# A change to a kernel

A Trainium2 kernel in Tile for eight cores. Each change is traced through the code before it is run; then its result is given, and at the end why.

## The inputs

From the reference program:

~~~python
kernel_name = 'mk_macaron_d1_jaxref_r8_d07b52'
~~~

The reference program's inputs, by name, type and shape, before any split over the cores:

~~~text
L0_attn_x: bfloat16 [4, 1024, 128]
L0_attn_w_qkv: bfloat16 [128, 384]
L0_attn_w_proj: bfloat16 [128, 128]
L0_ffn_router_w: bfloat16 [128, 14]
L0_ffn_rms_w: bfloat16 [14, 128]
L0_ffn_w1: bfloat16 [14, 128, 256]
L0_ffn_w2: bfloat16 [14, 256, 128]
L0_ffn_rms_w_s: bfloat16 [2, 128]
L0_ffn_w1_s: bfloat16 [2, 128, 256]
L0_ffn_w2_s: bfloat16 [2, 256, 128]
~~~

## The kernel

This version passes the check below.

~~~python
import math
import ml_dtypes
import numpy as np
import concourse.bass as bass
from concourse import mybir
from concourse.libnrt import PhysicalAddress, get_dma_mask_from_physical, logical_to_physical_core_id
F32 = mybir.dt.float32
BF16 = mybir.dt.bfloat16
U32 = mybir.dt.uint32
ACT = mybir.ActivationFunctionType
ALU = mybir.AluOpType
AX = mybir.AxisListType
EPS = 1e-5
RMS_EPS = 1.1920929e-07
GATE_EPS = 1e-9
NODE = 128
CHIP = 8
H, DH = 16, 8
SCALE = DH ** -0.5
def input_shard_spec():
    return {"L0_attn_x": (("core_a", "core_b"), None, None)}
def _bf(a):
    return np.asarray(a, np.float32).astype(ml_dtypes.bfloat16)
def _split3(v):
    v = np.asarray(v, np.float64)
    hi = _bf(v).astype(np.float64)
    mid = _bf(v - hi).astype(np.float64)
    lo = _bf(v - hi - mid).astype(np.float64)
    return hi, mid, lo
def _tables():
    slopes = np.array([2.0 ** (-0.5 * (i + 1)) for i in range(H)]) / SCALE
    hi, mid, lo = _split3(slopes)
    kc = np.zeros((2, 128, 8, 2, 64), np.float32)
    qc = np.zeros((2, 128, 512), np.float32)
    mk = np.zeros((2, 128, 64), np.float32)
    sc = np.zeros((128, 8), np.float32)
    u = np.arange(512)
    for par in range(2):
        tok_own = 2 * u + par
        tok_peer = 2 * u + 1 - par
        for r in range(4):
            for s, tok in enumerate((tok_own, tok_peer)):
                t2 = tok.reshape(8, 64)
                for j in range(3):
                    kc[par, 32 * r + 8 + j, :, s, :] = 8 * (t2 // 8)
                    kc[par, 32 * r + 11 + j, :, s, :] = t2 % 8
            for j in range(2):
                qc[par, 32 * r + 14 + j] = 128 * (u // 64) + 64
        w = np.arange(64)
        ktok = np.concatenate([2 * w + par, 2 * w + 1 - par])
        qtok = 2 * w + par
        mk[par] = (ktok[:, None] <= qtok[None, :])
    for g in range(4):
        for r in range(4):
            h = 4 * g + r
            for j in range(2):
                sc[32 * r + 8 + 3 * j, g] = hi[h]
                sc[32 * r + 9 + 3 * j, g] = mid[h]
                sc[32 * r + 10 + 3 * j, g] = lo[h]
                sc[32 * r + 14 + j, 4 + g] = -(hi, mid)[j][h]
    sel = np.zeros((128, 128), np.float32)
    for r in range(4):
        sel[32 * r + 8, 32 * r:32 * r + 32] = 1.0
    return kc.reshape(2, 128, 1024), qc, mk, sc, sel
def kernel(tc, ins, outs):
    nc = tc.nc
    x_in = ins["L0_attn_x"]
    out = outs[0]
    kc_np, qc_np, mk_np, sc_np, sel_np = _tables()
    kc_d = nc.inline_tensor(_bf(kc_np), name="kc_tab")
    qc_d = nc.inline_tensor(_bf(qc_np), name="qc_tab")
    mk_d = nc.inline_tensor(_bf(mk_np), name="mk_tab")
    sc_d = nc.inline_tensor(sc_np, name="sc_tab")
    sel_d = nc.inline_tensor(_bf(sel_np), name="sel_tab")
    idf_d = nc.inline_tensor(np.eye(128, dtype=np.float32), name="idf_tab")
    idb_d = nc.inline_tensor(_bf(np.eye(128)), name="idb_tab")
    misc_np = np.zeros((128, 24), np.float32)
    misc_np[:, 0:14] = np.arange(14)[None, :]
    misc_np[:, 16:18] = -0.5
    misc_np[:, 18:20] = -0.5
    misc_d = nc.inline_tensor(misc_np, name="misc_tab")
    gd = [nc.dram_tensor("gates_dram%d" % s, [14, 256], BF16) for s in range(2)]
    par = nc.sync.partition_id() % 2
    with (
        tc.sbuf_pool(name="const", bufs=1) as cp,
        tc.sbuf_pool(name="big", bufs=1) as bp,
        tc.sbuf_pool(name="work", bufs=2) as wp,
        tc.sbuf_pool(name="abuf", bufs=4) as ap_,
        tc.psum_pool(name="pz", bufs=2) as pz,
        tc.psum_pool(name="pacc", bufs=2) as pacc,
        tc.psum_pool(name="pm", bufs=2) as pm,
    ):
        xt = bp.tile([128, 4, 128], BF16, name="xt")
        xv = x_in[0].rearrange("(t p two) d -> two p t d", two=2, p=128)
        nc.sync.dma_start(xt[:], xv[bass.ds(par, 1)].squeeze(0))
        idf = cp.tile([128, 128], F32, name="idf")
        nc.scalar.dma_start(idf[:], idf_d[:])
        misc = cp.tile([128, 24], F32, name="misc")
        nc.scalar.dma_start(misc[:], misc_d[:])
        rw_b = cp.tile([128, 14], BF16, name="rw_b")
        nc.scalar.dma_start(rw_b[:], ins["L0_ffn_router_w"][:])
        rms_b = cp.tile([16, 128], BF16, name="rms_b")
        nc.sync.dma_start(rms_b[0:2, :], ins["L0_ffn_rms_w_s"][:])
        nc.sync.dma_start(rms_b[2:16, :], ins["L0_ffn_rms_w"][:])
        idb = cp.tile([128, 128], BF16, name="idb")
        nc.sync.dma_start(idb[:], idb_d[:])
        w1 = bp.tile([128, 16, 256], BF16, name="w1")
        w2 = bp.tile([128, 16, 2, 128], BF16, name="w2")
        nc.sync.dma_start(w1[:, 0:2], ins["L0_ffn_w1_s"][:].rearrange("e d f -> d e f"))
        nc.sync.dma_start(w2[:, 0:2], ins["L0_ffn_w2_s"][:].rearrange("e (p c) d -> p e c d", c=2))
        for a, b in ((0, 4), (4, 10), (10, 14)):
            nc.sync.dma_start(w1[:, 2 + a:2 + b], ins["L0_ffn_w1"][a:b].rearrange("e d f -> d e f"))
            nc.sync.dma_start(w2[:, 2 + a:2 + b], ins["L0_ffn_w2"][a:b].rearrange("e (p c) d -> p e c d", c=2))
        wqkv = bp.tile([128, 3, 4, 4, 8], BF16, name="wqkv")
        nc.sync.dma_start(wqkv[:], ins["L0_attn_w_qkv"][:].rearrange("d (t g r k) -> d t g r k", t=3, g=4, r=4))
        wpj = bp.tile([128, 4, 128], BF16, name="wpj")
        nc.gpsimd.memset(wpj[:], 0.0)
        wpv = ins["L0_attn_w_proj"][:].rearrange("(g r k) n -> r k g n", g=4, r=4)
        for r in range(4):
            nc.scalar.dma_start(wpj[32 * r:32 * r + 8], wpv[r])
        kc = bp.tile([128, 2, 512], BF16, name="kc")
        nc.sync.dma_start(kc[:], kc_d[:].rearrange("two p (s n) -> two p s n", s=2)[bass.ds(par, 1)].squeeze(0))
        qc = bp.tile([128, 512], BF16, name="qc")
        nc.sync.dma_start(qc[:], qc_d[:][bass.ds(par, 1)].squeeze(0))
        mk = cp.tile([128, 64], BF16, name="mk")
        nc.sync.dma_start(mk[:], mk_d[:][bass.ds(par, 1)].squeeze(0))
        sc = cp.tile([128, 8], F32, name="sc")
        nc.scalar.dma_start(sc[:], sc_d[:])
        sel = cp.tile([128, 128], BF16, name="sel")
        nc.scalar.dma_start(sel[:], sel_d[:])
        rw32 = cp.tile([128, 14], F32, name="rw32")
        nc.vector.tensor_copy(rw32[:], rw_b[:])
        rmp = pm.tile([128, 16], BF16, name="rmp", tag="m")
        nc.tensor.transpose(rmp[:], rms_b[:], idb[0:16, 0:16])
        rmsT = cp.tile([128, 16], F32, name="rmsT")
        nc.vector.tensor_copy(rmsT[:], rmp[:])
        w1s = bp.tile([128, 16, 256], BF16, name="w1s")
        for e in range(16):
            if e < 4:
                nc.vector.tensor_scalar(w1s[:, e], w1[:, e], rmsT[:, e:e + 1], None, ALU.mult)
            else:
                nc.gpsimd.tensor_scalar(w1s[:, e], w1[:, e], rmsT[:, e:e + 1], None, ALU.mult)
        wqa = bp.tile([128, 2, 4, 4, 32], BF16, name="wqa")
        nc.gpsimd.memset(wqa[:], 0.0)
        for t in range(2):
            nc.gpsimd.tensor_copy(wqa[:, t, :, :, 0:8], wqkv[:, t])
        vaug = bp.tile([128, 8, 16, 32], BF16, name="vaug")
        nc.gpsimd.memset(vaug[:], 1.0)
        hall = bp.tile([128, 2, 4, 2, 64], BF16, name="hall")
        hown = bp.tile([128, 2, 256], BF16, name="hown")
        hpeer = bp.tile([128, 2, 256], BF16, name="hpeer")
        kaug = [bp.tile([128, 2, 512], BF16, name="kaug%d" % g) for g in range(4)]
        qaug = [bp.tile([128, 512], BF16, name="qaug%d" % g) for g in range(4)]
        x1 = bp.tile([128, 4, 128], F32, name="x1")
        x2 = bp.tile([128, 4, 128], F32, name="x2")
        obuf = bp.tile([128, 4, 4, 2, 128], BF16, name="obuf")
        nc.vector.memset(obuf[:], 0.0)
        def ln_stats(src, s):
            mv = wp.tile([128, 2, 2], F32, name="mv")
            for t in range(2):
                st = wp.tile([128, 6], F32, name="st%d" % t)
                nc.vector.bn_stats(st[:], src[:, 2 * s + t])
                nc.vector.bn_aggr(mv[:, t], st[:])
            return mv
        def ffn_norm(src, s):
            mv = ln_stats(src, s)
            ab = wp.tile([128, 2, 2], F32, name="ab")
            nc.vector.tensor_scalar(ab[:, 0], mv[:, :, 1], EPS, None, ALU.add)
            nc.vector.tensor_scalar(ab[:, 1], mv[:, :, 1], 1.0 + RMS_EPS, RMS_EPS * EPS, ALU.mult, ALU.add)
            pw = wp.tile([128, 2, 2], F32, name="pw")
            nc.gpsimd.tensor_tensor(pw[:], ab[:], misc[:, 16:20].rearrange("p (a b) -> p a b", a=2), ALU.pow)
            xs = wp.tile([128, 2, 128], F32, name="xs")
            for t in range(2):
                nc.vector.tensor_scalar(xs[:, t], src[:, 2 * s + t], mv[:, t, 0:1], pw[:, 1, t:t + 1], ALU.subtract, ALU.mult)
            ir = wp.tile([128, 2], F32, name="ir")
            nc.vector.tensor_tensor(ir[:], pw[:, 0], ab[:, 1], ALU.mult)
            nc.vector.tensor_tensor(ir[:], ir[:], pw[:, 1], ALU.mult)
            tp = pm.tile([128, 2, 128], F32, name="tp", tag="m")
            for t in range(2):
                nc.tensor.transpose(tp[:, t], xs[:, t], idf[:])
            h16 = wp.tile([128, 256], BF16, name="h16")
            nc.vector.tensor_copy(h16[:], tp[:])
            h32 = wp.tile([128, 256], F32, name="h32")
            nc.scalar.copy(h32[:], tp[:])
            return h16, h32, ir
        def gates(h32, ir, s):
            lp = pm.tile([128, 2, 14], F32, name="lp", tag="m")
            for t in range(2):
                nc.tensor.matmul(lp[:, t], h32[:, 128 * t:128 * t + 128], rw32[:], start=True, stop=True)
            lg = wp.tile([128, 2, 14], F32, name="lg")
            nc.vector.tensor_tensor(lg[:], lp[:], ir[:].unsqueeze(2).to_broadcast([128, 2, 14]), ALU.mult)
            m8 = wp.tile([128, 2, 8], F32, name="m8")
            i8 = wp.tile([128, 2, 8], U32, name="i8")
            for t in range(2):
                nc.vector.max(m8[:, t], lg[:, t])
                nc.vector.max_index(i8[:, t], m8[:, t], lg[:, t])
            idx = wp.tile([128, 2, 2], F32, name="idx")
            nc.vector.tensor_copy(idx[:], i8[:, :, 0:2])
            ee = wp.tile([128, 2, 2, 14], F32, name="ee")
            d = wp.tile([128, 2, 14], F32, name="d")
            nc.vector.tensor_tensor(d[:], lg[:], m8[:, :, 0:1].to_broadcast([128, 2, 14]), ALU.subtract)
            th = wp.tile([128, 2, 14], F32, name="th")
            nc.scalar.activation(th[:], d[:], ACT.Tanh, scale=0.5)
            nc.vector.tensor_scalar(th[:], th[:], -1.0, 1.0, ALU.mult, ALU.add)
            rc = wp.tile([128, 2, 14], F32, name="rc")
            nc.vector.reciprocal(rc[:], th[:])
            nc.vector.tensor_scalar(ee[:, 0], rc[:], 2.0, -1.0, ALU.mult, ALU.add)
            io = misc[:, 0:14].unsqueeze(1).to_broadcast([128, 2, 14])
            o1 = wp.tile([128, 2, 14], F32, name="o1")
            o2 = wp.tile([128, 2, 14], F32, name="o2")
            nc.vector.tensor_tensor(o1[:], io, idx[:, :, 0:1].to_broadcast([128, 2, 14]), ALU.is_equal)
            nc.vector.tensor_tensor(o2[:], io, idx[:, :, 1:2].to_broadcast([128, 2, 14]), ALU.is_equal)
            nc.vector.tensor_tensor(o1[:], o1[:], o2[:], ALU.add)
            nc.vector.tensor_tensor(ee[:, 1], ee[:, 0], o1[:], ALU.mult)
            sm = wp.tile([128, 2, 2], F32, name="sm")
            nc.vector.tensor_reduce(sm[:], ee[:], AX.X, ALU.add)
            dn = wp.tile([128, 2], F32, name="dn")
            nc.vector.scalar_tensor_tensor(dn[:], sm[:, 0], GATE_EPS, sm[:, 1], ALU.mult, ALU.add)
            nc.vector.reciprocal(dn[:], dn[:])
            gt = wp.tile([128, 2, 14], F32, name="gt")
            nc.vector.tensor_tensor(gt[:], ee[:, 1], dn[:].unsqueeze(2).to_broadcast([128, 2, 14]), ALU.mult)
            gp = pm.tile([14, 2, 128], F32, name="gp", tag="m")
            for t in range(2):
                nc.tensor.transpose(gp[:, t], gt[:, t], idf[:])
            gT = wp.tile([14, 256], BF16, name="gT")
            nc.vector.tensor_copy(gT[:], gp[:])
            nc.sync.dma_start(gd[s][:], gT[:])
            G = wp.tile([128, 14, 256], BF16, name="G")
            nc.sync.dma_start(G[:, 0:6], gd[s][0:6].partition_broadcast(128))
            nc.sync.dma_start(G[:, 6:14], gd[s][6:14].partition_broadcast(128))
            return G
        def ffn(src, s, emit):
            h16, h32, ir = ffn_norm(src, s)
            G = gates(h32, ir, s)
            y = pacc.tile([128, 2, 128], F32, name="y", tag="acc")
            for k in range(8):
                z = pz.tile([128, 2, 2, 256], F32, name="z", tag="z")
                for e in range(2):
                    for c in range(2):
                        nc.tensor.matmul(z[:, e, c], w1s[:, 2 * k + e, c::2], h16[:], start=True, stop=True)
                a = ap_.tile([128, 2, 2, 256], BF16, name="a")
                nc.scalar.activation(a[:], z[:], ACT.Silu)
                if k:
                    a2 = ap_.tile([128, 2, 2, 256], BF16, name="a2")
                    gv = G[:, 2 * k - 2:2 * k].unsqueeze(2).to_broadcast([128, 2, 2, 256])
                    nc.vector.tensor_tensor(a2[:], a[:], gv, ALU.mult)
                    a = a2
                for t in range(2):
                    for e in range(2):
                        for c in range(2):
                            nc.tensor.matmul(
                                y[:, t], a[:, e, c, 128 * t:128 * t + 128], w2[:, 2 * k + e, c],
                                start=(k == 0 and t == 0 and e == 0 and c == 0), stop=(k == 7 and e == 1 and c == 1),
                                skip_group_check=True,
                            )
            emit(y)
        def attn_h(s):
            mv = ln_stats(x1, s)
            va = wp.tile([128, 2], F32, name="va")
            nc.vector.tensor_scalar(va[:], mv[:, :, 1], EPS, None, ALU.add)
            rs = wp.tile([128, 2], F32, name="rs")
            nc.gpsimd.tensor_tensor(rs[:], va[:], misc[:, 16:18], ALU.pow)
            hn = wp.tile([128, 2, 128], BF16, name="hn")
            for t in range(2):
                nc.vector.tensor_scalar(hn[:, t], x1[:, 2 * s + t], mv[:, t, 0:1], rs[:, t:t + 1], ALU.subtract, ALU.mult)
            tp = pm.tile([128, 256], BF16, name="tpb", tag="m")
            for t in range(2):
                nc.tensor.transpose(tp[:, 128 * t:128 * t + 128], hn[:, t], idb[:])
            nc.vector.tensor_copy(hown[:, s], tp[:])
            nc.gpsimd.tensor_copy(hall[:, s, :, 0], hown[:, s].rearrange("p (a n) -> p a n", a=4))
        def phys(logical):
            return logical_to_physical_core_id(logical, 0, trn_type="TRN2")
        def engines(src, dst, n, skip=0):
            free = get_dma_mask_from_physical(src, dst)
            got = [e for e in range(16) if free >> e & 1][skip:skip + n]
            assert len(got) == n, (src, dst, free)
            return sum(1 << e for e in got)
        def send_peer(cc, s):
            for arm in tc.SwitchCoreId([mybir.EngineType.Pool], n=NODE):
                me = arm.pa.phys
                base = arm.logical - arm.logical % CHIP
                peer = phys(base + ((arm.logical % CHIP) ^ 1))
                pa = PhysicalAddress.from_phys(peer)
                cc.remote_dma(
                    hpeer[:, s], hown[:, s], remote_sem=cc.sems[s], pid=pa.pnc, routing_id=pa.rid,
                    dma_engine_mask=engines(me, peer, 8),
                )
            cc.wait_inc(cc.sems[s], 8, acquire=[hpeer[:, s]])
        def send_root(cc, s, fin):
            for arm in tc.SwitchCoreId([mybir.EngineType.Pool], n=NODE):
                me = arm.pa.phys
                rank = arm.logical % CHIP
                root = phys(arm.logical - rank)
                pa = PhysicalAddress.from_phys(root)
                for t in range(2):
                    cc.remote_dma(
                        obuf[:, 2 * s + t, rank // 2, rank % 2], fin[:, t], remote_sem=cc.sems[2 + s], pid=pa.pnc, routing_id=pa.rid,
                        dma_engine_mask=engines(me, root, 4, 4 * t),
                    )
                if rank == 0:
                    cc.wait_inc(cc.sems[2 + s], 64, acquire=[obuf[:, 2 * s:2 * s + 2]])
        def qkv(s):
            nc.vector.tensor_copy(hall[:, s, :, 1], hpeer[:, s].rearrange("p (a n) -> p a n", a=4))
            for g in range(4):
                qp = pm.tile([128, 256], F32, name="qp", tag="m")
                nc.tensor.matmul(qp[:], wqa[:, 0, g].rearrange("d r k -> d (r k)"), hown[:, s], start=True, stop=True)
                nc.vector.scalar_tensor_tensor(qaug[g][:, 256 * s:256 * s + 256], qp[:], sc[:, g:g + 1], qc[:, 256 * s:256 * s + 256], ALU.add, ALU.add)
                kp = pm.tile([128, 512], F32, name="kp", tag="m")
                nc.tensor.matmul(kp[:], wqa[:, 1, g].rearrange("d r k -> d (r k)"), hall[:, s].rearrange("d a b n -> d (a b n)"), start=True, stop=True)
                nc.vector.scalar_tensor_tensor(kaug[g][:, s], kp[:], sc[:, 4 + g:5 + g], kc[:, s], ALU.add, ALU.add)
            vp = pm.tile([128, 4, 128], F32, name="vp", tag="m")
            for b in range(4):
                nc.tensor.matmul(vp[:, b], hall[:, s, b].rearrange("d a n -> d (a n)"), wqkv[:, 2].rearrange("d g r k -> d (g r k)"), start=True, stop=True)
            for b in range(4):
                nc.vector.tensor_copy(vaug[:, 4 * s + b, :, 0:8], vp[:, b].rearrange("p (h k) -> p h k", k=8))
        UNITS = (
            [[(0, 0, 256), (1, 64, 192), (3, 192, 64)], [(2, 128, 128)]],
            [[(0, 0, 256), (1, 0, 256)], [(2, 0, 256), (3, 0, 256)], [(4, 0, 256), (5, 64, 192), (7, 192, 64)], [(6, 128, 128)]],
        )
        def attn(s):
            oT = []
            for g in range(4):
                acc = pacc.tile([128, 256], F32, name="acc", tag="acc")
                nparts = sum(len(u) for u in UNITS[s])
                for rp in range(2):
                    cnt = 0
                    for unit in UNITS[s]:
                        S = pz.tile([128, 2, 512], F32, name="S", tag="z")
                        n = sum(w for _, _, w in unit)
                        for rr in range(2):
                            r = 2 * rp + rr
                            o = 0
                            for kb, q0, w in unit:
                                ks = kaug[g][32 * r:32 * r + 16, kb // 4, 128 * (kb % 4):128 * (kb % 4) + 128]
                                nc.tensor.matmul(
                                    S[:, rr, o:o + w], ks, qaug[g][32 * r:32 * r + 16, 256 * s + q0:256 * s + q0 + w],
                                    start=True, stop=True, tile_position=(32 * r, 0),
                                )
                                o += w
                        P = ap_.tile([128, 2, 512], BF16, name="P")
                        nc.scalar.activation(P[:, :, 0:n], S[:, :, 0:n], ACT.Exp, scale=SCALE)
                        o = 0
                        for kb, q0, w in unit:
                            if 256 * s + q0 == 64 * kb:
                                mb = mk[:].unsqueeze(1).to_broadcast([128, 2, 64])
                                nc.vector.tensor_tensor(P[:, :, o:o + 64], P[:, :, o:o + 64], mb, ALU.mult)
                            o += w
                        o = 0
                        for kb, q0, w in unit:
                            for rr in range(2):
                                r = 2 * rp + rr
                                nc.tensor.matmul(
                                    acc[32 * r:32 * r + 32, q0:q0 + w], vaug[:, kb, 4 * g + r], P[:, rr, o:o + w],
                                    start=(cnt == 0), stop=(cnt == nparts - 1), tile_position=(0, 32 * r), skip_group_check=True,
                                )
                            cnt += 1
                            o += w
                ab = wp.tile([128, 256], BF16, name="accs")
                nc.vector.tensor_copy(ab[:], acc[:])
                R = pm.tile([128, 256], F32, name="R", tag="m")
                nc.tensor.matmul(R[:], sel[:], ab[:], start=True, stop=True)
                rec = wp.tile([128, 256], F32, name="rec")
                nc.vector.reciprocal(rec[:], R[:])
                o_ = wp.tile([128, 256], BF16, name="oT%d" % g)
                nc.vector.tensor_tensor(o_[:], ab[:], rec[:], ALU.mult)
                oT.append(o_)
            for t in range(2):
                pp = pm.tile([128, 128], F32, name="pp", tag="m")
                for g in range(4):
                    nc.tensor.matmul(pp[:], oT[g][:, 128 * t:128 * t + 128], wpj[:, g], start=(g == 0), stop=(g == 3))
                nc.vector.tensor_tensor(x2[:, 2 * s + t], pp[:], x1[:, 2 * s + t], ALU.add)
        with tc.collective(
            replica_groups=[list(range(8))], shared_outs=[hpeer[:], obuf[:]], sems=4,
        ) as cc:
            for s in range(2):
                def emit1(y, s=s):
                    nc.vector.scalar_tensor_tensor(x1[:, 2 * s:2 * s + 2], y[:], 0.5, xt[:, 2 * s:2 * s + 2], ALU.mult, ALU.add)
                ffn(xt, s, emit1)
                attn_h(s)
                send_peer(cc, s)
            for s in range(2):
                qkv(s)
                attn(s)
            for s in range(2):
                fin = wp.tile([128, 2, 128], BF16, name="fin")
                def emit2(y, s=s, fin=fin):
                    nc.vector.scalar_tensor_tensor(fin[:], y[:], 0.5, x2[:, 2 * s:2 * s + 2], ALU.mult, ALU.add)
                ffn(x2, s, emit2)
                send_root(cc, s, fin)
        ov = out[:].rearrange("b (t p q) d -> p t b (q d)", t=4, q=2)
        for t in range(4):
            nc.sync.dma_start(ov[:, t], obuf[:, t].rearrange("p b q d -> p b (q d)"))
~~~

## The check

Each version is built for the chip and then run in the instruction-level simulator with its race detector on. The run must end, and the outputs must be finite and agree with the reference within bounds. A version can fail by a data race, a semaphore race, a deadlock, NaN or inf, wrong values, a read of memory that it has not written, or a refusal by the build. The simulator fills memory that was never written with NaN and refuses most reads of bytes that still belong to an earlier tile. Tile gives a tile its slot at its first write; tiles of one tag take their slots in the order in which the code first writes them, while other ready work may be reordered; a deadlock over slots is found when the kernel is built.

## Change 1, to the kernel above

~~~diff
--- before.py
+++ after.py
@@ -58,34 +58,31 @@
                 sc[32 * r + 9 + 3 * j, g] = mid[h]
                 sc[32 * r + 10 + 3 * j, g] = lo[h]
                 sc[32 * r + 14 + j, 4 + g] = -(hi, mid)[j][h]
-    sel = np.zeros((128, 128), np.float32)
-    for r in range(4):
-        sel[32 * r + 8, 32 * r:32 * r + 32] = 1.0
-    return kc.reshape(2, 128, 1024), qc, mk, sc, sel
+    return kc.reshape(2, 128, 1024), qc, mk, sc
 def kernel(tc, ins, outs):
     nc = tc.nc
     x_in = ins["L0_attn_x"]
     out = outs[0]
-    kc_np, qc_np, mk_np, sc_np, sel_np = _tables()
+    kc_np, qc_np, mk_np, sc_np = _tables()
     kc_d = nc.inline_tensor(_bf(kc_np), name="kc_tab")
     qc_d = nc.inline_tensor(_bf(qc_np), name="qc_tab")
     mk_d = nc.inline_tensor(_bf(mk_np), name="mk_tab")
     sc_d = nc.inline_tensor(sc_np, name="sc_tab")
-    sel_d = nc.inline_tensor(_bf(sel_np), name="sel_tab")
     idf_d = nc.inline_tensor(np.eye(128, dtype=np.float32), name="idf_tab")
     idb_d = nc.inline_tensor(_bf(np.eye(128)), name="idb_tab")
     misc_np = np.zeros((128, 24), np.float32)
     misc_np[:, 0:14] = np.arange(14)[None, :]
-    misc_np[:, 16:18] = -0.5
-    misc_np[:, 18:20] = -0.5
+    misc_np[:, 16:20] = -0.5
     misc_d = nc.inline_tensor(misc_np, name="misc_tab")
-    gd = [nc.dram_tensor("gates_dram%d" % s, [14, 256], BF16) for s in range(2)]
+    gd = [nc.dram_tensor("gates_dram%d" % s, [14, 256], BF16) for s in range(4)]
     par = nc.sync.partition_id() % 2
     with (
         tc.sbuf_pool(name="const", bufs=1) as cp,
         tc.sbuf_pool(name="big", bufs=1) as bp,
         tc.sbuf_pool(name="work", bufs=2) as wp,
-        tc.sbuf_pool(name="abuf", bufs=4) as ap_,
+        tc.sbuf_pool(name="abuf", bufs=12) as ap_,
+        tc.sbuf_pool(name="gbuf", bufs=4) as gp_,
+        tc.sbuf_pool(name="pbuf", bufs=6) as pp_,
         tc.psum_pool(name="pz", bufs=2) as pz,
         tc.psum_pool(name="pacc", bufs=2) as pacc,
         tc.psum_pool(name="pm", bufs=2) as pm,
@@ -93,31 +90,30 @@
         xt = bp.tile([128, 4, 128], BF16, name="xt")
         xv = x_in[0].rearrange("(t p two) d -> two p t d", two=2, p=128)
         nc.sync.dma_start(xt[:], xv[bass.ds(par, 1)].squeeze(0))
+        rms_b = cp.tile([16, 128], BF16, name="rms_b")
+        nc.scalar.dma_start(rms_b[0:2, :], ins["L0_ffn_rms_w_s"][:])
+        nc.scalar.dma_start(rms_b[2:16, :], ins["L0_ffn_rms_w"][:])
+        idb = cp.tile([128, 128], BF16, name="idb")
+        nc.scalar.dma_start(idb[:], idb_d[:])
+        w1 = bp.tile([128, 16, 256], BF16, name="w1")
+        w2 = bp.tile([128, 16, 2, 128], BF16, name="w2")
+        nc.scalar.dma_start(w1[:, 0:2], ins["L0_ffn_w1_s"][:].rearrange("e d f -> d e f"))
+        misc = cp.tile([128, 24], F32, name="misc")
+        nc.scalar.dma_start(misc[:], misc_d[:])
         idf = cp.tile([128, 128], F32, name="idf")
         nc.scalar.dma_start(idf[:], idf_d[:])
-        misc = cp.tile([128, 24], F32, name="misc")
-        nc.scalar.dma_start(misc[:], misc_d[:])
+        nc.sync.dma_start(w1[:, 2:6], ins["L0_ffn_w1"][0:4].rearrange("e d f -> d e f"))
         rw_b = cp.tile([128, 14], BF16, name="rw_b")
         nc.scalar.dma_start(rw_b[:], ins["L0_ffn_router_w"][:])
-        rms_b = cp.tile([16, 128], BF16, name="rms_b")
-        nc.sync.dma_start(rms_b[0:2, :], ins["L0_ffn_rms_w_s"][:])
-        nc.sync.dma_start(rms_b[2:16, :], ins["L0_ffn_rms_w"][:])
-        idb = cp.tile([128, 128], BF16, name="idb")
-        nc.sync.dma_start(idb[:], idb_d[:])
-        w1 = bp.tile([128, 16, 256], BF16, name="w1")
-        w2 = bp.tile([128, 16, 2, 128], BF16, name="w2")
-        nc.sync.dma_start(w1[:, 0:2], ins["L0_ffn_w1_s"][:].rearrange("e d f -> d e f"))
-        nc.sync.dma_start(w2[:, 0:2], ins["L0_ffn_w2_s"][:].rearrange("e (p c) d -> p e c d", c=2))
+        nc.scalar.dma_start(w2[:, 0:2], ins["L0_ffn_w2_s"][:].rearrange("e (p c) d -> p e c d", c=2))
+        for a, b in ((4, 10), (10, 14)):
+            nc.sync.dma_start(w1[:, 2 + a:2 + b], ins["L0_ffn_w1"][a:b].rearrange("e d f -> d e f"))
         for a, b in ((0, 4), (4, 10), (10, 14)):
-            nc.sync.dma_start(w1[:, 2 + a:2 + b], ins["L0_ffn_w1"][a:b].rearrange("e d f -> d e f"))
             nc.sync.dma_start(w2[:, 2 + a:2 + b], ins["L0_ffn_w2"][a:b].rearrange("e (p c) d -> p e c d", c=2))
         wqkv = bp.tile([128, 3, 4, 4, 8], BF16, name="wqkv")
         nc.sync.dma_start(wqkv[:], ins["L0_attn_w_qkv"][:].rearrange("d (t g r k) -> d t g r k", t=3, g=4, r=4))
-        wpj = bp.tile([128, 4, 128], BF16, name="wpj")
-        nc.gpsimd.memset(wpj[:], 0.0)
-        wpv = ins["L0_attn_w_proj"][:].rearrange("(g r k) n -> r k g n", g=4, r=4)
-        for r in range(4):
-            nc.scalar.dma_start(wpj[32 * r:32 * r + 8], wpv[r])
+        wpj = bp.tile([128, 128], BF16, name="wpj")
+        nc.sync.dma_start(wpj[:], ins["L0_attn_w_proj"][:])
         kc = bp.tile([128, 2, 512], BF16, name="kc")
         nc.sync.dma_start(kc[:], kc_d[:].rearrange("two p (s n) -> two p s n", s=2)[bass.ds(par, 1)].squeeze(0))
         qc = bp.tile([128, 512], BF16, name="qc")
@@ -125,28 +121,15 @@
         mk = cp.tile([128, 64], BF16, name="mk")
         nc.sync.dma_start(mk[:], mk_d[:][bass.ds(par, 1)].squeeze(0))
         sc = cp.tile([128, 8], F32, name="sc")
-        nc.scalar.dma_start(sc[:], sc_d[:])
-        sel = cp.tile([128, 128], BF16, name="sel")
-        nc.scalar.dma_start(sel[:], sel_d[:])
+        nc.sync.dma_start(sc[:], sc_d[:])
         rw32 = cp.tile([128, 14], F32, name="rw32")
-        nc.vector.tensor_copy(rw32[:], rw_b[:])
+        rmsT = cp.tile([128, 16], F32, name="rmsT")
         rmp = pm.tile([128, 16], BF16, name="rmp", tag="m")
         nc.tensor.transpose(rmp[:], rms_b[:], idb[0:16, 0:16])
-        rmsT = cp.tile([128, 16], F32, name="rmsT")
         nc.vector.tensor_copy(rmsT[:], rmp[:])
         w1s = bp.tile([128, 16, 256], BF16, name="w1s")
-        for e in range(16):
-            if e < 4:
-                nc.vector.tensor_scalar(w1s[:, e], w1[:, e], rmsT[:, e:e + 1], None, ALU.mult)
-            else:
-                nc.gpsimd.tensor_scalar(w1s[:, e], w1[:, e], rmsT[:, e:e + 1], None, ALU.mult)
         wqa = bp.tile([128, 2, 4, 4, 32], BF16, name="wqa")
-        nc.gpsimd.memset(wqa[:], 0.0)
-        for t in range(2):
-            nc.gpsimd.tensor_copy(wqa[:, t, :, :, 0:8], wqkv[:, t])
         vaug = bp.tile([128, 8, 16, 32], BF16, name="vaug")
-        nc.gpsimd.memset(vaug[:], 1.0)
-        hall = bp.tile([128, 2, 4, 2, 64], BF16, name="hall")
         hown = bp.tile([128, 2, 256], BF16, name="hown")
         hpeer = bp.tile([128, 2, 256], BF16, name="hpeer")
         kaug = [bp.tile([128, 2, 512], BF16, name="kaug%d" % g) for g in range(4)]
@@ -154,7 +137,13 @@
         x1 = bp.tile([128, 4, 128], F32, name="x1")
         x2 = bp.tile([128, 4, 128], F32, name="x2")
         obuf = bp.tile([128, 4, 4, 2, 128], BF16, name="obuf")
-        nc.vector.memset(obuf[:], 0.0)
+        neg = misc[:, 16:20].rearrange("p (a b) -> p a b", a=2)
+        def prep_w1(e):
+            eng = nc.scalar if e < 4 else (nc.gpsimd if e >= 9 else nc.vector)
+            if e < 4:
+                nc.scalar.activation(w1s[:, e], w1[:, e], ACT.Copy, scale=rmsT[:, e:e + 1])
+            else:
+                eng.tensor_scalar(w1s[:, e], w1[:, e], rmsT[:, e:e + 1], None, ALU.mult)
         def ln_stats(src, s):
             mv = wp.tile([128, 2, 2], F32, name="mv")
             for t in range(2):
@@ -165,25 +154,24 @@
         def ffn_norm(src, s):
             mv = ln_stats(src, s)
             ab = wp.tile([128, 2, 2], F32, name="ab")
+            nc.vector.tensor_scalar(ab[:, 1], mv[:, :, 1], 1.0 + RMS_EPS, RMS_EPS * EPS, ALU.mult, ALU.add)
             nc.vector.tensor_scalar(ab[:, 0], mv[:, :, 1], EPS, None, ALU.add)
-            nc.vector.tensor_scalar(ab[:, 1], mv[:, :, 1], 1.0 + RMS_EPS, RMS_EPS * EPS, ALU.mult, ALU.add)
             pw = wp.tile([128, 2, 2], F32, name="pw")
-            nc.gpsimd.tensor_tensor(pw[:], ab[:], misc[:, 16:20].rearrange("p (a b) -> p a b", a=2), ALU.pow)
+            nc.gpsimd.tensor_tensor(pw[:], ab[:], neg, ALU.pow)
             xs = wp.tile([128, 2, 128], F32, name="xs")
+            tp = pm.tile([128, 2, 128], F32, name="tp", tag="m")
             for t in range(2):
                 nc.vector.tensor_scalar(xs[:, t], src[:, 2 * s + t], mv[:, t, 0:1], pw[:, 1, t:t + 1], ALU.subtract, ALU.mult)
-            ir = wp.tile([128, 2], F32, name="ir")
-            nc.vector.tensor_tensor(ir[:], pw[:, 0], ab[:, 1], ALU.mult)
-            nc.vector.tensor_tensor(ir[:], ir[:], pw[:, 1], ALU.mult)
-            tp = pm.tile([128, 2, 128], F32, name="tp", tag="m")
-            for t in range(2):
                 nc.tensor.transpose(tp[:, t], xs[:, t], idf[:])
             h16 = wp.tile([128, 256], BF16, name="h16")
             nc.vector.tensor_copy(h16[:], tp[:])
             h32 = wp.tile([128, 256], F32, name="h32")
-            nc.scalar.copy(h32[:], tp[:])
+            nc.vector.tensor_copy(h32[:], tp[:])
+            ir = wp.tile([128, 2], F32, name="ir")
+            nc.vector.tensor_tensor(ir[:], pw[:, 0], ab[:, 1], ALU.mult)
+            nc.vector.tensor_tensor(ir[:], ir[:], pw[:, 1], ALU.mult)
             return h16, h32, ir
-        def gates(h32, ir, s):
+        def gates(h32, ir, dram):
             lp = pm.tile([128, 2, 14], F32, name="lp", tag="m")
             for t in range(2):
                 nc.tensor.matmul(lp[:, t], h32[:, 128 * t:128 * t + 128], rw32[:], start=True, stop=True)
@@ -193,24 +181,25 @@
             i8 = wp.tile([128, 2, 8], U32, name="i8")
             for t in range(2):
                 nc.vector.max(m8[:, t], lg[:, t])
-                nc.vector.max_index(i8[:, t], m8[:, t], lg[:, t])
-            idx = wp.tile([128, 2, 2], F32, name="idx")
-            nc.vector.tensor_copy(idx[:], i8[:, :, 0:2])
             ee = wp.tile([128, 2, 2, 14], F32, name="ee")
             d = wp.tile([128, 2, 14], F32, name="d")
             nc.vector.tensor_tensor(d[:], lg[:], m8[:, :, 0:1].to_broadcast([128, 2, 14]), ALU.subtract)
             th = wp.tile([128, 2, 14], F32, name="th")
             nc.scalar.activation(th[:], d[:], ACT.Tanh, scale=0.5)
-            nc.vector.tensor_scalar(th[:], th[:], -1.0, 1.0, ALU.mult, ALU.add)
-            rc = wp.tile([128, 2, 14], F32, name="rc")
-            nc.vector.reciprocal(rc[:], th[:])
-            nc.vector.tensor_scalar(ee[:, 0], rc[:], 2.0, -1.0, ALU.mult, ALU.add)
+            for t in range(2):
+                nc.vector.max_index(i8[:, t], m8[:, t], lg[:, t])
+            idx = wp.tile([128, 2, 2], F32, name="idx")
+            nc.vector.tensor_copy(idx[:], i8[:, :, 0:2])
             io = misc[:, 0:14].unsqueeze(1).to_broadcast([128, 2, 14])
             o1 = wp.tile([128, 2, 14], F32, name="o1")
             o2 = wp.tile([128, 2, 14], F32, name="o2")
             nc.vector.tensor_tensor(o1[:], io, idx[:, :, 0:1].to_broadcast([128, 2, 14]), ALU.is_equal)
             nc.vector.tensor_tensor(o2[:], io, idx[:, :, 1:2].to_broadcast([128, 2, 14]), ALU.is_equal)
             nc.vector.tensor_tensor(o1[:], o1[:], o2[:], ALU.add)
+            nc.vector.tensor_scalar(th[:], th[:], -1.0, 1.0, ALU.mult, ALU.add)
+            rc = wp.tile([128, 2, 14], F32, name="rc")
+            nc.vector.reciprocal(rc[:], th[:])
+            nc.vector.tensor_scalar(ee[:, 0], rc[:], 2.0, -1.0, ALU.mult, ALU.add)
             nc.vector.tensor_tensor(ee[:, 1], ee[:, 0], o1[:], ALU.mult)
             sm = wp.tile([128, 2, 2], F32, name="sm")
             nc.vector.tensor_reduce(sm[:], ee[:], AX.X, ALU.add)
@@ -224,36 +213,33 @@
                 nc.tensor.transpose(gp[:, t], gt[:, t], idf[:])
             gT = wp.tile([14, 256], BF16, name="gT")
             nc.vector.tensor_copy(gT[:], gp[:])
-            nc.sync.dma_start(gd[s][:], gT[:])
+            nc.sync.dma_start(dram[:], gT[:])
             G = wp.tile([128, 14, 256], BF16, name="G")
-            nc.sync.dma_start(G[:, 0:6], gd[s][0:6].partition_broadcast(128))
-            nc.sync.dma_start(G[:, 6:14], gd[s][6:14].partition_broadcast(128))
+            nc.sync.dma_start(G[:, 0:6], dram[0:6].partition_broadcast(128))
+            nc.sync.dma_start(G[:, 6:14], dram[6:14].partition_broadcast(128))
             return G
-        def ffn(src, s, emit):
-            h16, h32, ir = ffn_norm(src, s)
-            G = gates(h32, ir, s)
-            y = pacc.tile([128, 2, 128], F32, name="y", tag="acc")
-            for k in range(8):
-                z = pz.tile([128, 2, 2, 256], F32, name="z", tag="z")
+        def new_y():
+            return pacc.tile([128, 2, 128], F32, name="y", tag="acc")
+        def unit(k, h16, G, y):
+            z = pz.tile([128, 2, 2, 256], F32, name="z", tag="z")
+            for e in range(2):
+                for c in range(2):
+                    nc.tensor.matmul(z[:, e, c], w1s[:, 2 * k + e, c::2], h16[:], start=True, stop=True)
+            a = ap_.tile([128, 2, 2, 256], BF16, name="a")
+            nc.scalar.activation(a[:], z[:], ACT.Silu)
+            if k:
+                a2 = gp_.tile([128, 2, 2, 256], BF16, name="a2")
+                gv = G[:, 2 * k - 2:2 * k].unsqueeze(2).to_broadcast([128, 2, 2, 256])
+                nc.vector.tensor_tensor(a2[:], a[:], gv, ALU.mult)
+                a = a2
+            for t in range(2):
                 for e in range(2):
                     for c in range(2):
-                        nc.tensor.matmul(z[:, e, c], w1s[:, 2 * k + e, c::2], h16[:], start=True, stop=True)
-                a = ap_.tile([128, 2, 2, 256], BF16, name="a")
-                nc.scalar.activation(a[:], z[:], ACT.Silu)
-                if k:
-                    a2 = ap_.tile([128, 2, 2, 256], BF16, name="a2")
-                    gv = G[:, 2 * k - 2:2 * k].unsqueeze(2).to_broadcast([128, 2, 2, 256])
-                    nc.vector.tensor_tensor(a2[:], a[:], gv, ALU.mult)
-                    a = a2
-                for t in range(2):
-                    for e in range(2):
-                        for c in range(2):
-                            nc.tensor.matmul(
-                                y[:, t], a[:, e, c, 128 * t:128 * t + 128], w2[:, 2 * k + e, c],
-                                start=(k == 0 and t == 0 and e == 0 and c == 0), stop=(k == 7 and e == 1 and c == 1),
-                                skip_group_check=True,
-                            )
-            emit(y)
+                        nc.tensor.matmul(
+                            y[:, t], a[:, e, c, 128 * t:128 * t + 128], w2[:, 2 * k + e, c],
+                            start=(k == 0 and t == 0 and e == 0 and c == 0), stop=(k == 7 and e == 1 and c == 1),
+                            skip_group_check=True,
+                        )
         def attn_h(s):
             mv = ln_stats(x1, s)
             va = wp.tile([128, 2], F32, name="va")
@@ -261,13 +247,11 @@
             rs = wp.tile([128, 2], F32, name="rs")
             nc.gpsimd.tensor_tensor(rs[:], va[:], misc[:, 16:18], ALU.pow)
             hn = wp.tile([128, 2, 128], BF16, name="hn")
+            tp = pm.tile([128, 256], BF16, name="tpb", tag="m")
             for t in range(2):
                 nc.vector.tensor_scalar(hn[:, t], x1[:, 2 * s + t], mv[:, t, 0:1], rs[:, t:t + 1], ALU.subtract, ALU.mult)
-            tp = pm.tile([128, 256], BF16, name="tpb", tag="m")
-            for t in range(2):
                 nc.tensor.transpose(tp[:, 128 * t:128 * t + 128], hn[:, t], idb[:])
             nc.vector.tensor_copy(hown[:, s], tp[:])
-            nc.gpsimd.tensor_copy(hall[:, s, :, 0], hown[:, s].rearrange("p (a n) -> p a n", a=4))
         def phys(logical):
             return logical_to_physical_core_id(logical, 0, trn_type="TRN2")
         def engines(src, dst, n, skip=0):
@@ -300,93 +284,140 @@
                 if rank == 0:
                     cc.wait_inc(cc.sems[2 + s], 64, acquire=[obuf[:, 2 * s:2 * s + 2]])
         def qkv(s):
-            nc.vector.tensor_copy(hall[:, s, :, 1], hpeer[:, s].rearrange("p (a n) -> p a n", a=4))
+            ho = hown[:, s].rearrange("p (a n) -> p a n", a=4)
+            hp = hpeer[:, s].rearrange("p (a n) -> p a n", a=4)
             for g in range(4):
+                kp = pm.tile([128, 4, 2, 64], F32, name="kp", tag="m")
+                wk = wqa[:, 1, g].rearrange("d r k -> d (r k)")
+                nc.tensor.matmul(kp[:, :, 0], wk, ho, start=True, stop=True)
+                nc.tensor.matmul(kp[:, :, 1], wk, hp, start=True, stop=True)
+                nc.vector.scalar_tensor_tensor(kaug[g][:, s], kp[:].rearrange("p a b n -> p (a b n)"), sc[:, 4 + g:5 + g], kc[:, s], ALU.add, ALU.add)
                 qp = pm.tile([128, 256], F32, name="qp", tag="m")
                 nc.tensor.matmul(qp[:], wqa[:, 0, g].rearrange("d r k -> d (r k)"), hown[:, s], start=True, stop=True)
                 nc.vector.scalar_tensor_tensor(qaug[g][:, 256 * s:256 * s + 256], qp[:], sc[:, g:g + 1], qc[:, 256 * s:256 * s + 256], ALU.add, ALU.add)
-                kp = pm.tile([128, 512], F32, name="kp", tag="m")
-                nc.tensor.matmul(kp[:], wqa[:, 1, g].rearrange("d r k -> d (r k)"), hall[:, s].rearrange("d a b n -> d (a b n)"), start=True, stop=True)
-                nc.vector.scalar_tensor_tensor(kaug[g][:, s], kp[:], sc[:, 4 + g:5 + g], kc[:, s], ALU.add, ALU.add)
-            vp = pm.tile([128, 4, 128], F32, name="vp", tag="m")
-            for b in range(4):
-                nc.tensor.matmul(vp[:, b], hall[:, s, b].rearrange("d a n -> d (a n)"), wqkv[:, 2].rearrange("d g r k -> d (g r k)"), start=True, stop=True)
-            for b in range(4):
-                nc.vector.tensor_copy(vaug[:, 4 * s + b, :, 0:8], vp[:, b].rearrange("p (h k) -> p h k", k=8))
-        UNITS = (
-            [[(0, 0, 256), (1, 64, 192), (3, 192, 64)], [(2, 128, 128)]],
-            [[(0, 0, 256), (1, 0, 256)], [(2, 0, 256), (3, 0, 256)], [(4, 0, 256), (5, 64, 192), (7, 192, 64)], [(6, 128, 128)]],
-        )
-        def attn(s):
-            oT = []
-            for g in range(4):
-                acc = pacc.tile([128, 256], F32, name="acc", tag="acc")
-                nparts = sum(len(u) for u in UNITS[s])
+                if g == 0:
+                    wv = wqkv[:, 2].rearrange("d g r k -> d (g r k)")
+                    vp = pm.tile([128, 4, 16, 8], F32, name="vp", tag="m")
+                    for b in range(4):
+                        for i, hx in enumerate((ho, hp)):
+                            nc.tensor.matmul(vp[64 * i:64 * i + 64, b].rearrange("p h k -> p (h k)"), hx[:, b], wv, start=True, stop=True, tile_position=(0, 64 * i))
+                    nc.vector.tensor_copy(vaug[:, 4 * s:4 * s + 4, :, 0:8].rearrange("p b h k -> p (b h) k"), vp[:].rearrange("p b h k -> p (b h) k"))
+        def s_units(s, gs):
+            b = 4 * s
+            units = []
+            for g in gs:
                 for rp in range(2):
-                    cnt = 0
-                    for unit in UNITS[s]:
-                        S = pz.tile([128, 2, 512], F32, name="S", tag="z")
-                        n = sum(w for _, _, w in unit)
-                        for rr in range(2):
-                            r = 2 * rp + rr
-                            o = 0
-                            for kb, q0, w in unit:
-                                ks = kaug[g][32 * r:32 * r + 16, kb // 4, 128 * (kb % 4):128 * (kb % 4) + 128]
-                                nc.tensor.matmul(
-                                    S[:, rr, o:o + w], ks, qaug[g][32 * r:32 * r + 16, 256 * s + q0:256 * s + q0 + w],
-                                    start=True, stop=True, tile_position=(32 * r, 0),
-                                )
-                                o += w
-                        P = ap_.tile([128, 2, 512], BF16, name="P")
-                        nc.scalar.activation(P[:, :, 0:n], S[:, :, 0:n], ACT.Exp, scale=SCALE)
-                        o = 0
-                        for kb, q0, w in unit:
-                            if 256 * s + q0 == 64 * kb:
-                                mb = mk[:].unsqueeze(1).to_broadcast([128, 2, 64])
-                                nc.vector.tensor_tensor(P[:, :, o:o + 64], P[:, :, o:o + 64], mb, ALU.mult)
-                            o += w
-                        o = 0
-                        for kb, q0, w in unit:
-                            for rr in range(2):
-                                r = 2 * rp + rr
-                                nc.tensor.matmul(
-                                    acc[32 * r:32 * r + 32, q0:q0 + w], vaug[:, kb, 4 * g + r], P[:, rr, o:o + w],
-                                    start=(cnt == 0), stop=(cnt == nparts - 1), tile_position=(0, 32 * r), skip_group_check=True,
-                                )
-                            cnt += 1
-                            o += w
-                ab = wp.tile([128, 256], BF16, name="accs")
-                nc.vector.tensor_copy(ab[:], acc[:])
-                R = pm.tile([128, 256], F32, name="R", tag="m")
-                nc.tensor.matmul(R[:], sel[:], ab[:], start=True, stop=True)
-                rec = wp.tile([128, 256], F32, name="rec")
-                nc.vector.reciprocal(rec[:], R[:])
-                o_ = wp.tile([128, 256], BF16, name="oT%d" % g)
-                nc.vector.tensor_tensor(o_[:], ab[:], rec[:], ALU.mult)
-                oT.append(o_)
-            for t in range(2):
+                    if s:
+                        units.append((rp, 512, [(g, 0, 0, 256, 0), (g, 1, 0, 256, 256)], False))
+                        units.append((rp, 512, [(g, 2, 0, 256, 0), (g, 3, 0, 256, 256)], False))
+                    units.append((rp, 512, [
+                        (g, b, 0, 256, 192), (g, b + 3, 192, 64, 0), (g, b + 2, 128, 64, 64), (g, b + 1, 64, 64, 128),
+                        (g, b + 2, 192, 64, 448)], True))
+            for rp in range(2):
+                units.append((rp, 256, [(gs[0], b + 1, 128, 128, 0), (gs[1], b + 1, 128, 128, 128)], False))
+            return units
+        def attn_pair(s, gs):
+            acc = {g: pacc.tile([128, 256], F32, name="acc", tag="acc") for g in gs}
+            units = s_units(s, gs)
+            seen = set()
+            for ui, (rp, wid, pieces, masked) in enumerate(units):
+                S = pz.tile([128, 2, 512], F32, name="S", tag="z")
+                for g, kb, q0, w, o in pieces:
+                    for i in range(2):
+                        r = 2 * rp + i
+                        ks = kaug[g][32 * r:32 * r + 16, kb // 4, 128 * (kb % 4):128 * (kb % 4) + 128]
+                        nc.tensor.matmul(
+                            S[:, i, o:o + w], ks, qaug[g][32 * r:32 * r + 16, 256 * s + q0:256 * s + q0 + w],
+                            start=True, stop=True, tile_position=(32 * r, 0),
+                        )
+                P = pp_.tile([128, 2, 512], BF16, name="P")
+                nc.scalar.activation(P[:, :, 0:wid], S[:, :, 0:wid], ACT.Exp, scale=SCALE)
+                if masked:
+                    for i in range(2):
+                        v = P[:, i, 0:256].rearrange("p (a n) -> p a n", a=4)
+                        nc.vector.tensor_tensor(v, v, mk[:].unsqueeze(1).to_broadcast([128, 4, 64]), ALU.mult)
+                for g, kb, q0, w, o in pieces:
+                    for i in range(2):
+                        r = 2 * rp + i
+                        nc.tensor.matmul(
+                            acc[g][32 * r:32 * r + 32, q0:q0 + w], vaug[:, kb, 4 * g + r], P[:, i, o:o + w],
+                            start=(g, r) not in seen, stop=(ui >= len(units) - 2),
+                            tile_position=(0, 32 * r), skip_group_check=True,
+                        )
+                        seen.add((g, r))
+            out_ = []
+            for g in gs:
+                ab = wp.tile([128, 256], BF16, name="accs%d" % g)
+                nc.vector.tensor_copy(ab[:], acc[g][:])
+                out_.append(ab)
+            return out_
+        def attn_out(s, abs_):
+            for t in range(2):
+                tp = pm.tile([128, 16, 32], BF16, name="otp", tag="m")
+                for g in range(4):
+                    nc.tensor.transpose(tp[:, 4 * g:4 * g + 4].rearrange("p r k -> p (r k)"), abs_[g][:, 128 * t:128 * t + 128], idb[:])
+                rec = wp.tile([128, 16, 1], F32, name="rec")
+                nc.vector.reciprocal(rec[:], tp[:, :, 8:9])
+                o_ = wp.tile([128, 16, 8], BF16, name="o_")
+                nc.vector.tensor_tensor(o_[:], tp[:, :, 0:8], rec[:].to_broadcast([128, 16, 8]), ALU.mult)
+                tq = pm.tile([128, 128], BF16, name="tq", tag="m")
+                nc.tensor.transpose(tq[:], o_[:].rearrange("p h k -> p (h k)"), idb[:])
+                oT = wp.tile([128, 128], BF16, name="oT")
+                nc.vector.tensor_copy(oT[:], tq[:])
                 pp = pm.tile([128, 128], F32, name="pp", tag="m")
-                for g in range(4):
-                    nc.tensor.matmul(pp[:], oT[g][:, 128 * t:128 * t + 128], wpj[:, g], start=(g == 0), stop=(g == 3))
+                nc.tensor.matmul(pp[:], oT[:], wpj[:], start=True, stop=True)
                 nc.vector.tensor_tensor(x2[:, 2 * s + t], pp[:], x1[:, 2 * s + t], ALU.add)
+        ov = out[:].rearrange("b (t p q) d -> p t b (q d)", t=4, q=2)
         with tc.collective(
             replica_groups=[list(range(8))], shared_outs=[hpeer[:], obuf[:]], sems=4,
         ) as cc:
+            for e in range(4):
+                prep_w1(e)
+            pre = [ffn_norm(xt, 0)]
+            nc.vector.tensor_copy(rw32[:], rw_b[:])
+            pre.append(ffn_norm(xt, 1))
+            G = [gates(pre[0][1], pre[0][2], gd[0])]
+            for e in range(4, 16):
+                prep_w1(e)
+            nc.gpsimd.memset(wqa[:], 0.0)
+            for t in range(2):
+                nc.gpsimd.tensor_copy(wqa[:, t, :, :, 0:8], wqkv[:, t])
+            nc.gpsimd.memset(vaug[:], 1.0)
+            nc.gpsimd.memset(obuf[:], 0.0)
+            G.append(gates(pre[1][1], pre[1][2], gd[1]))
             for s in range(2):
-                def emit1(y, s=s):
-                    nc.vector.scalar_tensor_tensor(x1[:, 2 * s:2 * s + 2], y[:], 0.5, xt[:, 2 * s:2 * s + 2], ALU.mult, ALU.add)
-                ffn(xt, s, emit1)
-                attn_h(s)
-                send_peer(cc, s)
+                y = new_y()
+                for k in range(8):
+                    unit(k, pre[s][0], G[s], y)
+                nc.vector.scalar_tensor_tensor(x1[:, 2 * s:2 * s + 2], y[:], 0.5, xt[:, 2 * s:2 * s + 2], ALU.mult, ALU.add)
+                if s == 0:
+                    attn_h(0)
+            send_peer(cc, 0)
+            attn_h(1)
+            qkv(0)
+            send_peer(cc, 1)
+            with tc.manual_schedule(engines={mybir.EngineType.Activation}):
+                abs_ = attn_pair(0, (0, 1)) + attn_pair(0, (2, 3))
+                attn_out(0, abs_)
+                qkv(1)
+                abs_ = attn_pair(1, (0, 1))
+                p0 = ffn_norm(x2, 0)
+                g0 = gates(p0[1], p0[2], gd[2])
+                abs_ = abs_ + attn_pair(1, (2, 3))
+                attn_out(1, abs_)
+                y = new_y()
+                for k in range(8):
+                    if k == 6:
+                        p1 = ffn_norm(x2, 1)
+                    unit(k, p0[0], g0, y)
+                fin = [wp.tile([128, 2, 128], BF16, name="fin") for _ in range(2)]
+                nc.vector.scalar_tensor_tensor(fin[0][:], y[:], 0.5, x2[:, 0:2], ALU.mult, ALU.add)
+                g1 = gates(p1[1], p1[2], gd[3])
+                y = new_y()
+                for k in range(8):
+                    unit(k, p1[0], g1, y)
+                nc.vector.scalar_tensor_tensor(fin[1][:], y[:], 0.5, x2[:, 2:4], ALU.mult, ALU.add)
             for s in range(2):
-                qkv(s)
-                attn(s)
-            for s in range(2):
-                fin = wp.tile([128, 2, 128], BF16, name="fin")
-                def emit2(y, s=s, fin=fin):
-                    nc.vector.scalar_tensor_tensor(fin[:], y[:], 0.5, x2[:, 2 * s:2 * s + 2], ALU.mult, ALU.add)
-                ffn(x2, s, emit2)
-                send_root(cc, s, fin)
-        ov = out[:].rearrange("b (t p q) d -> p t b (q d)", t=4, q=2)
-        for t in range(4):
-            nc.sync.dma_start(ov[:, t], obuf[:, t].rearrange("p b q d -> p b (q d)"))
+                send_root(cc, s, fin[s])
+                for t in range(2 * s, 2 * s + 2):
+                    nc.sync.dma_start(ov[:, t], obuf[:, t].rearrange("p b q d -> p b (q d)"))
~~~

### Trace

**Step 1. Hunks in order.**
- Tables: `sel` is dropped, `misc_np[:, 16:20] = -0.5` merges two lines, and `gd` grows to 4 DRAM tensors.
- Pools: `abuf` has 12 bufs; `gbuf` (4) and `pbuf` (6) are new. PSUM pools are unchanged.
- Loads move between the scalar and sync queues. `wpj` becomes a plain [128,128].
- `w1s` scaling becomes `prep_w1`, on three engines. `hall` is gone. The `obuf` memset leaves its place before the collective.
- `ffn_norm` and `gates` are reordered; `ffn` is split into `new_y` and `unit`.
- `qkv`: `kp` comes from two matmuls, and `vp` from two column tiles.
- Attention: `s_units`, `attn_pair` and `attn_out` replace `attn`.
- Main: everything runs inside `tc.collective`, partly under `manual_schedule`. Output DMAs are interleaved with `send_root`.

**Step 2. Tables, loads and names.** `misc` columns 16 to 19 hold -0.5 as before, and `neg` views them as [128,2,2]. `rw32` is written by `nc.vector.tensor_copy(rw32[:], rw_b[:])` ahead of the first `gates`. `w1[:, 2:6]`, then 6:12 and 12:16, cover the 14 routed experts, and `w2` has the same three pieces. No DMA casts. `prep_w1` for e=0..3 is an ACT Copy with a [128,1] scale, for 4..8 VectorE, and for 9..15 GpSimd, all on SBUF. All 16 slices are written before `unit(0)`.

**Step 3. Space.** `a` takes 12×2 KiB, `a2` 4×2 KiB and `P` 6×2 KiB, 44 KiB in all against 24 KiB before. The large tiles (`w1`, `w2`, `w1s`, `vaug`, `obuf`, `kaug` at 8 KiB each, the rest smaller) leave ample room. PSUM is 2 slots × 2 banks for `z`, 2 banks for `acc` and 2 for `m`, which is 8.

**Step 4. Slots in `work`.** Does calling both `ffn_norm`s first overrun two slots? `h16`, `h32` and `ir` hold pre[0] and pre[1]. The third writer is `p0`, after both FFN loops. `G[0]`, `G[1]`, `g0` and `g1` follow the same pattern. `accs0` to `accs3` are separate tags; the s=1 writers take second slots. Two `fin` tiles fit two slots. At each first write, every accessor of the tile two back comes earlier in the code, so code order is a valid linear order.

**Step 5. `manual_schedule` on Activation.** Can fixed ACT order cross tag order? `S` and `z` share tag `z`, first written in code order, and the ACT readers stand in that same order. Tanh in `gates(..., gd[2])` needs x2[:, 0:2], from `attn_out(0, abs_)` earlier. `p1` at k=6 needs `attn_out(1, abs_)`, also earlier. `tp`, `lp`, `gp` each leave tag `m` by a VectorE read. No cycle is found.

**Step 6. `qkv`.** `kp[:, :, 0]` is [128,4,64], matching `ho`; `kp[:, :, 1]` takes `hp`. Both are start/stop in one 2 KiB bank. The second start clears bits but not data, and nothing accumulates later, as the Trainium skill's PSUM page states. The flattened order (a b n) equals the old `hall` order and `kc`. For `vp`, i=0 writes partitions 0..63 and i=1 writes 64..127, at column tiles 0 and 64. Quadrants differ and no row tiles differ. The copy into `vaug` merges b (stride 512) with h (16×32=512) correctly. The ones in column 8 come from the memset before.

**Step 7. `s_units` coverage, s=0.** The masked unit's columns are 192..447 (kb 0, q 0..255), 0..63 (kb 3, q 192), 64..127 (kb 2, q 128), 128..191 (kb 1, q 64) and 448..511 (kb 2, q 192). The mask covers P columns 0..255, whose last 64 are kb 0, q 0..63. All four are diagonal blocks. The tail unit gives kb 1, q 128..255 for each g. Every causal pair appears once. For s=1, kb 0..3 have full width, and b=4 repeats the pattern.

**Step 8. Accumulation flags.** The first piece of each (g, r) spans all 256 columns: kb 0 at s=0, and kb 0 in the first unmasked unit at s=1. Its start clears only quadrant r of that acc bank. Later pieces add. For `S`, row tiles r=2rp and 2rp+1 write separate banks i=0 and i=1, so the row-tile collision does not arise. Slot reuse waits for Exp.

**Step 9. `attn_out`.** Four bf16 transposes fill 1024 bytes of one bank with even runs. Column 32h+8 is the denominator, and `reciprocal` reads it at element alignment. The multiply has one PSUM input. `tq` gives (h k) by token, and `wpj` rows are (h k). The arithmetic agrees with the old form.

**Step 10. Peer exchange.** `cc.sems[0]` and `cc.sems[1]` each get 8 increments, one wait each. All cores send 0 before waiting 0, then 1. `qkv(0)` reads `hpeer[:, 0]`, and a peer may meanwhile write `hpeer[:, 1]`, which is other bytes. Closed.

**Step 11. `obuf`.** The old memset stood before `with tc.collective(... shared_outs=[hpeer[:], obuf[:]] ...)`. Now `nc.gpsimd.memset(obuf[:], 0.0)` stands inside it. On rank 0 the same bytes are written by ranks 0..7 through `obuf[:, 2 * s + t, rank // 2, rank % 2]`. What orders rank 0's memset before rank 2's write? Rank 2 waits on `sems[0]` and `sems[1]`, both fed by rank 3 only. Rank 0 exchanges only with rank 1. `wait_inc(cc.sems[2 + s], 64, ...)` orders rank 0's later reads after the writes, not the memset before them. The remaining edge is the collective's own readiness handshake, which names `obuf` at entry. If taken there, it covers accesses before entry and not this memset. The handshake's position is not in the printed lines; if it came at the first remote DMA instead, the memset would precede it.

**Step 12. Root gather.** Each of 8 ranks sends 2 DMAs on 4 engines, 64 increments, matching the wait. Output DMAs for t=0,1 read slices acquired by the first wait; the second send targets slices 2 and 3. Closed.

**Step 13. Weighing.** Arithmetic, PSUM use and slots hold up. The one open place is the `obuf` memset inside the collective: no printed edge orders it with writes from ranks 2..7 into rank 0. It would run long before those writes, so values would stay right and a race detector would be what objects. The forecast is a data race on `obuf`, with a pass as the close alternative should the handshake follow the memset.

Verdict before the run: it fails with a data race (chance of passing: 45 in 100).

### Result

The version failed with a data race.

~~~text
concourse.bass_interp.WorkerRaceCondition: Worker process crashed during simulation: 1 (exit code 1)
Worker 1 raised bass_rust.RaceCondition: Multi-core race on obuf_178: prior op issued by core 0, current op issued by core 2 (detected on core 0)
WRITE(obuf_178) without proper synchronization with prior op WRITE(obuf_178) which is core 0 Pool instruction #19, but this WRITE is only synchronized with core 0 Pool instructions through #4.
Prior Instruction I-297 :  PL Memset wait:S[DMAHOSTGEN0_88]>=16 out=[dt.bfloat16@obuf_178_set:[[4096, 128], [1, 4096]]] mode=Const constant=0  update:S[Pool_88]++1 layer=timed_kernel
Current Instruction I-2167 :  PL RemoteDMAHostgenTriggerAnt wait:S[monotonic_255]>=R[Pool_monotonic_255_cnt] out=[dt.bfloat16@obuf_178_set+256:[[4096, 128], [1, 128]]] in=[dt.bfloat16@fin_1969_set:[[256, 128], [1, 128]]] local_sem_update=SyncUpdate(sync_type='semaphore', id=120, ant_name='DMAHOSTGEN3_88', update_mode='sem-add-imm', update_value=4, update_reg=None) dma_engine_masks=[15] alu_ops=[0] n_srcs=[1] n_dsts=[1] dst_core_ids=[4] dst_routing_ids=[0] dst_write_sems=[103] dst_write_sem_names=['collective_2_88'] src_core_ids=[256] src_read_sems=[256] src_read_sem_names=['']  layer=timed_ker [cut]
Prior Instruction Traceback:
File "kernel.py", line 386, in kernel
nc.gpsimd.memset(obuf[:], 0.0)
Current Instruction Traceback:
File "kernel.py", line 421, in kernel
send_root(cc, s, fin[s])
File "kernel.py", line 280, in send_root
cc.remote_dma(
~~~

## Trying a fix

Step 11 found this: core 0's Pool memset #19 (I-297) of `obuf` is unordered with core 2's write I-2167, synchronized only through #4. The memset must precede the collective's entry; other ranks still need the zeros, and VectorE at the old place is proven. `hpeer` has no local write.

~~~diff
--- before.py
+++ after.py
@@ -138,4 +138,5 @@
         x2 = bp.tile([128, 4, 128], F32, name="x2")
         obuf = bp.tile([128, 4, 4, 2, 128], BF16, name="obuf")
+        nc.vector.memset(obuf[:], 0.0)
         neg = misc[:, 16:20].rearrange("p (a b) -> p a b", a=2)
         def prep_w1(e):
@@ -384,5 +385,4 @@
                 nc.gpsimd.tensor_copy(wqa[:, t, :, :, 0:8], wqkv[:, t])
             nc.gpsimd.memset(vaug[:], 1.0)
-            nc.gpsimd.memset(obuf[:], 0.0)
             G.append(gates(pre[1][1], pre[1][2], gd[1]))
             for s in range(2):
~~~

The zeros are written before the collective that names `obuf` in `shared_outs`, in the order and on the engine of the passing kernel, so every remote write should follow them. No count or space total changes. Core 2 had reached its first root send, so much of the schedule already ran. What remains is a fault hidden behind this one: the second half, the interleaved output DMAs or the final values. Chance of passing: 87 in 100.

The patched version passed the check.

The run confirms that zeroing `obuf` before the collective closes the race and that nothing else fails the check; the patched version was not run on a chip. The patch cures the fault. The cause's "must precede the collective's entry" is too strong: any order up to each remote sender would do, and where readiness is signalled is not printed. The patch gives up the Pool placement; a GpSimd memset just before the `with` is an alternative.

## Why change 1 failed

A local write of a buffer in `shared_outs` that is meant to precede the peers' writes needs an order that reaches each core that writes into the same bytes remotely. Here the data exchange joins only neighbouring pairs, so the other ranks know of rank 0 only what an earlier signal carries, likely the readiness given for the collective. Before the change, the VectorE memset of `obuf` stood ahead of the `with` and was covered.

On a chip the memset runs early and the sends come only after core 2's two FFN passes and attention, so the bytes should come out right (not run); only the checker objects.

The trace in hindsight. The forecast was right, and by the true cause. Step 11 decided it: "Rank 0 exchanges only with rank 1", so the exchange gives ranks 2 to 7 no order after rank 0's memset. Its open doubt, whether the readiness handshake stands at entry or at the first remote DMA, rested on lines not printed. The message settles that the memset is not covered, and the patched version passes with the memset ahead of the collective.

Step 5's order and the counts of steps 7, 10 and 12 hold (64 increments from 8 ranks × 2 DMAs × 4 engines).

To carry over. When a change moves a local write of a buffer listed in `shared_outs` into the collective, check for an edge from that write to every peer that later sends into the same bytes, or, for a write meant to follow their data, from the arrival to the write; a `wait_inc` on arrival orders only what comes later on the receiver.
